# A change to a kernel

A Trainium2 kernel in raw Bass. Each change is traced through the code before it is run; then its result is given, and at the end why.

## The inputs

From the reference program:

~~~python
kernel_name = 'mk_gnn_resnorm_d1_gnn_r64_372df4'
_drawn_inputs = setup_inputs
def setup_inputs(seed: int=0):
    np.random.seed(seed)
    _w = jnp.asarray
    def _rec_inputs():
        import jax
        import jax.numpy as jnp
        _gk = jax.random.key(seed)
        x = -0.000202 + 1 * jax.random.normal(jax.random.fold_in(_gk, 1), (100000, 128), jnp.float32)
        src = jax.random.randint(jax.random.fold_in(_gk, 2), (25000,), 0, 100000, jnp.int32)
        dst = jax.random.randint(jax.random.fold_in(_gk, 3), (25000,), 0, 100000, jnp.int32)
        _o = jnp.argsort(dst, stable=True)
        src = src[_o]
        dst = dst[_o]
        edge_attr_3 = 0.00011001 + 1.00018 * jax.random.normal(jax.random.fold_in(_gk, 11), (25000, 3), jnp.float32)
        edge_weight1 = jax.random.uniform(jax.random.fold_in(_gk, 13), (25000, 1), jnp.float32, 0.0, 1)
        node_vec = jax.random.uniform(jax.random.fold_in(_gk, 14), (100000,), jnp.float32, 0.0, 0.999973)
        return (x, src, dst, edge_attr_3, edge_weight1, node_vec)
    x, src, dst, edge_attr_3, edge_weight1, node_vec = _rec_inputs()
    def _L0_gnn_setup():
        import jax, jax.numpy as jnp
        import numpy as np
        N_NODES = 50000
        N_EDGES = 25000
        HIDDEN = 128
        SPATIAL = 3
        SCORE_HIDDEN = 128
        EPS = 1e-12
        key = jax.random.key(seed)
        ks = jax.random.split(key, 12)
        s = 0.02
        return {'h': jax.random.normal(ks[0], (N_NODES, HIDDEN), dtype=jnp.float32), 'edge_index': jax.random.randint(ks[1], (2, N_EDGES), 0, N_NODES, dtype=jnp.int64), 'rel_pos': jax.random.normal(ks[2], (N_EDGES, SPATIAL), dtype=jnp.float32), 'distance': jax.random.uniform(ks[3], (N_EDGES, 1), dtype=jnp.float32), 'node_weight': jax.random.uniform(ks[4], (N_NODES,), dtype=jnp.float32), 'W1': jax.random.normal(ks[5], (2 * HIDDEN + SPATIAL + 1, SCORE_HIDDEN), dtype=jnp.float32) * s, 'b1': jnp.zeros((SCORE_HIDDEN,), dtype=jnp.float32), 'W2': jax.random.normal(ks[6], (SCORE_HIDDEN, SCORE_HIDDEN), dtype=jnp.float32) * s, 'b2': jnp.zeros((SCORE_HIDDEN,), dtype=jnp.float32), 'W3': jax.random.normal(ks[7], (SCORE_HIDDEN, 1), dtype=jnp.float32) * s, 'b3': jnp.zeros((1,), dtype=jnp.float32), 'Wv': jax.random.normal(ks[8], (HIDDEN, HIDDEN), dtype=jnp.float32) * s}
    _L0_gnn_all = _L0_gnn_setup()
    _L0_gnn_in = {k: v for k, v in _L0_gnn_all.items() if k in ('W1', 'b1', 'W2', 'b2', 'W3', 'b3', 'Wv')}
    del _L0_gnn_all
    return {'x': x, 'src': src, 'dst': dst, 'edge_attr_3': edge_attr_3, 'edge_weight1': edge_weight1, 'node_vec': node_vec, 'L0_gnn_W1': _L0_gnn_in['W1'], 'L0_gnn_b1': _L0_gnn_in['b1'], 'L0_gnn_W2': _L0_gnn_in['W2'], 'L0_gnn_b2': _L0_gnn_in['b2'], 'L0_gnn_W3': _L0_gnn_in['W3'], 'L0_gnn_b3': _L0_gnn_in['b3'], 'L0_gnn_Wv': _L0_gnn_in['Wv']}
def setup_inputs(seed=0):
    import zlib
    import numpy as np
    out = dict(_drawn_inputs(seed))
    spreads = {'L0_gnn_b1': (0.0, 2.0), 'L0_gnn_b2': (0.0, 2.0)}
    factors = {'edge_attr_3': 25.245,
     'edge_weight1': 64.0,
     'node_vec': 3.821,
     'L0_gnn_W1': 8.0,
     'L0_gnn_W2': 22.713,
     'L0_gnn_W3': 8.0}
    for name, (base, spread) in spreads.items():
        noise = np.random.default_rng([zlib.crc32(name.encode()), seed]).standard_normal(out[name].shape)
        drawn = base * np.exp(spread * noise) if base else spread * noise
        out[name] = jnp.asarray(drawn.astype(out[name].dtype))
    for name, factor in factors.items():
        out[name] = (out[name] * factor).astype(out[name].dtype)
    return out
~~~

## The kernel

This version passes the check below. Parts that the changes do not touch are left out, as marked.

~~~python
from contextlib import ExitStack
import concourse.bass as bass
from concourse import mybir
F32 = mybir.dt.float32
BF16 = mybir.dt.bfloat16
I32 = mybir.dt.int32
ALU = mybir.AluOpType
ACT = mybir.ActivationFunctionType
P = 128
N = 100000
E = 25000
H = 128
TPG = 4
GE = TPG * P
G = -(-E // GE)
EP = G * GE
XW = H + 1
BR = 16
BN = P * BR
NB = -(-N // BN)
LASTROW = N - BN
RING = 4
ITERS = -(-(G + 3) // RING) * RING
ROUNDS = ITERS // RING
AHEAD = 2
ACT_ROWS = 13
RW = H + XW
XO = 2
T = G * TPG
CH = EP // 16
ROWLEN = EP // P
BUCKET = 1024
CAP = 352
SORTW = 512
PITCH = 1024
PAD = 256
NEAR = 3
BIG = 1.0e9
STEPS = 18
EPS_LN = 1e-5
EPS_DEN = 1e-12
FAR = -1.0e38
SKIP = float(1 << 20)
MAGIC = float(0x5F3759DF)
assert ITERS % RING == 0 and NB <= G
def gnn_kernel(nc, xw, snd_nat, rcv_nat, id_nat, key_row, iota, tri, ef_t, w1, b1, w2, b2, w3, b3, wv, eye, out):
    far_d = nc.dram_tensor("far_d", (G, GE), BF16).ap()
    rec_d = nc.dram_tensor("rec_d", (EP, RW), F32).ap()
    srt_d = nc.dram_tensor("srt_d", (EP + 2, 2), F32).ap()
    buckets_d = nc.dram_tensor("buckets_d", (P, PITCH), F32).ap()
    with ExitStack() as ctx:
        def sb(name, shape, dt=F32):
            return ctx.enter_context(nc.sbuf_tensor(name, shape, dt))
        def ps(name, shape):
            return ctx.enter_context(nc.psum_tensor(name, shape, F32))
        def sem(name):
            return ctx.enter_context(nc.semaphore(name))
        ident = sb("ident", [P, P])
        nident = sb("nident", [P, P])
        ident16 = sb("ident16", [P, P], BF16)
# ... lines 61 to 96 left out
        sidx = sb("sidx", [P, RING, TPG], I32)
        hs = sb("hs", [P, RING, TPG, XW])
        rec = sb("rec", [P, RING, TPG, XW])
        back = sb("back", [P, RING, TPG, RW])
        ef = sb("ef", [4, RING, GE])
        far = sb("far", [P, RING, GE], BF16)
        res = sb("res", [P, RING, TPG, H])
        xin = sb("xin", [P, RING, BR, XW])
        xout = sb("xout", [P, XO, BR, H])
        hT = sb("hT", [P, 2, 2, GE])
# ... lines 107 to 112 left out
        def part(size):
            at[0] += size
            return shared[:, at[0] - size:at[0]]
# ... lines 116 to 121 left out
        hot16 = part(GE).bitcast(BF16).rearrange("p (r q b) -> p r q b", r=2, q=TPG)
        bucket = part(PITCH)
        counts = part(P)
        incl = part(P)
# ... lines 126 to 129 left out
        other = part(SORTW)
        pick = part(NEAR * ROWLEN).rearrange("p (n j) -> p n j", n=NEAR)
        srt = part(2 * ROWLEN).rearrange("p (j w) -> p j w", w=2)
        parts = part(3 * ROWLEN).rearrange("p (n j) -> p n j", n=3)
        bno = sb("bno", [P, T])
        junk16 = sb("junk16", [P, TPG, P])
# ... lines 136 to 141 left out
        cols = sb("cols", [P, 16])
        picki = sb("picki", [P, NEAR], I32)
        flag = sb("flag", [P, 1], I32)
        q_i = sb("q_i", [P, T], I32)
        v, yb = th1, [x1, x2]
        rden = sb("rden", [P, 2, TPG])
        st = sb("st", [P, 2, BR, 6])
        cw = sb("cw", [P, 6, BR])
        rs = sb("rs", [P, 2, 2, BR])
        p_hT = ps("p_hT", [P, 2, GE])
        p_1 = ps("p_1", [P, GE])
        p_2 = ps("p_2", [P, GE])
        p_dt = ps("p_dt", [P, 2, GE])
        p_w = ps("p_w", [P, GE])
        p_m = ps("p_m", [P, TPG, H])
        S = {n: sem(n) for n in (
            "w_in", "t_in", "far_out", "b_in", "setup", "consts_ready", "pool_turn",
            "chunk_in", "chunk_used", "slow", "rank_staged", "rank_scattered", "rank_free", "halo_ready", "halo_out",
            "hot_ready", "cnt_ready", "pos_ready", "placed_ready", "place_done", "buckets_ready", "count_row", "count_col",
            "viol", "viol_sum", "flag_ready", "bucket_out", "pick_ready", "picked", "srt_ready", "srt_out", "hot_made",
            "sorted_done", "kept", "srt_in", "srt_T", "far_ready",
            "tables_ready", "gidx_ready", "T_ready", "hT_ready", "mm1_done", "th1_ready", "x1_ready", "proj_ready", "rec_msg",
            "mm2_done", "th2_ready", "x2_ready", "s_ready", "rec_s", "rec_written",
            "ridx_ready", "sidx_ready", "sb_ready", "m_ready", "dt_ready", "pa_ready", "mT_ready",
            "v_ready", "z_ready", "agg_ready", "rden_ready", "y_done", "edge_stats", "chain2", "res_ready",
            "dense_stats", "chain1", "norm_done", "norm2_done", "dense_written")}
        hs_in = [sem(f"hs_in{r}") for r in range(RING)]
        hk_in = [sem(f"hk_in{r}") for r in range(RING)]
        ef_in = [sem(f"ef_in{r}") for r in range(RING)]
        far_in = [sem(f"far_in{r}") for r in range(RING)]
        back_in = [sem(f"back_in{r}") for r in range(RING)]
        rec_out = [sem(f"rec_out{r}") for r in range(RING)]
        hk_out = [sem(f"hk_out{r}") for r in range(RING)]
        x_in = [sem(f"x_in{r}") for r in range(RING)]
        stored = [sem(f"stored{r}") for r in range(XO)]
# ... lines 177 to 179 left out
            def __init__(self, k, u):
                self.k, self.u = k, u
                self.fixed = isinstance(k, int)
            def i(self, d=0):
                return self.k * RING + (self.u - d)
            def slot(self, d=0, n=RING):
                return (self.u - d) % n
            def live(self, d=0, count=G):
                return not self.fixed or 0 <= self.i(d) < count
        def wait(eng, s, t, d, per=1, off=0):
            if t.fixed and t.i(d) < 0:
                return
            eng.wait_ge(s, t.i(d) * per + (per + off))
        def wait_round(eng, sems, t, d, per):
            if t.fixed and t.i(d) < 0:
                return
            n = len(sems)
            eng.wait_ge(sems[t.slot(d, n)], t.k * (per * (RING // n)) + (((t.u - d) // n + 1) * per))
        def rounds(eng, body, extra=0):
            for u in range(RING):
                body(Turn(0, u))
            with eng.Fori(1, ROUNDS - 2) as k:
                for u in range(RING):
                    body(Turn(k, u))
            for k in (ROUNDS - 2, ROUNDS - 1):
                for u in range(RING):
                    body(Turn(k, u))
            for u in range(extra):
                body(Turn(ROUNDS, u))
        def column(table, g, fixed):
            return table[:, g * TPG:(g + 1) * TPG] if fixed else table[:, bass.ds(g * TPG, TPG)]
        xflat = xin[:].rearrange("p r b h -> p (r b h)")
        kb_i = xflat[:, 0:CH].bitcast(I32)
        kb = xflat[:, CH:2 * CH]
        jrow = xflat[:, 2 * CH:3 * CH]
        jm = xflat[:, 3 * CH:4 * CH]
        junk = xflat[:, 4 * CH:5 * CH]
        @block.sync
        def _(sp):
            for to, frm in ((snd_t[:], snd_nat), (rcv_t[:], rcv_nat), (idrel[:], id_nat)):
                sp.dma_start(to, frm).then_inc(S["t_in"], 16)
            for to, frm in ((ident[:], eye), (w1a[:], w1[0:H, :]), (w1b[:], w1[H:2 * H, :]), (w1c[:], w1[2 * H:, :]),
                            (w2s[:], w2), (w3s[:], w3), (wvs[:], wv), (brow[:, 0, :], b1), (brow[:, 1, :], b2),
                            (brow[:, 2, :], b3), (slot_no[:], iota[:, 0:CAP].to_broadcast((P, CAP))), (small, tri)):
                sp.dma_start(to, frm).then_inc(S["w_in"], 16)
            sp.wait_ge(S["consts_ready"], 1)
            sp.dma_start(bias3[:], bparts[:]).then_inc(S["b_in"], 16)
            sp.wait_ge(S["halo_ready"], 1)
            sp.dma_start(srt_d[0:1, :], halo[:, 0:2]).then_inc(S["halo_out"], 16)
            sp.dma_start(srt_d[EP + 1:EP + 2, :], halo[:, 2:4]).then_inc(S["halo_out"], 16)
            sp.wait_ge(S["buckets_ready"], 1)
            sp.dma_start(buckets_d, bucket).then_inc(S["bucket_out"], 16)
            sp.wait_ge(S["flag_ready"], 1)
            unfit = sp.value_load(flag[0:1, 0:1], min_val=0, max_val=1)
            with sp.If(unfit):
                sp.dma_start(jrow, iota[:, 0:CH].to_broadcast((P, CH))).then_inc(S["chunk_in"], 16)
                with sp.Fori(0, EP // CH) as c:
                    sp.wait_ge(S["chunk_used"], c + 1)
                    sp.dma_start(kb_i, key_row[:, bass.ds(c * CH, CH)].to_broadcast((P, CH))).then_inc(S["chunk_in"], 16)
                sp.wait_ge(S["sorted_done"], 1)
            def sorted_tables():
                with sp.If(unfit):
                    sp.sem_inc(S["kept"], 1)
                with sp.Else():
                    sp.wait_ge(S["srt_ready"], 1)
                    sp.dma_start(srt_d[1:EP + 1, :].rearrange("(p j) w -> p j w", p=P), srt).then_inc(S["srt_out"], 16)
                    sp.wait_ge(S["srt_out"], 16)
                sp.wait_ge(S["halo_out"], 32)
                for to, first in ((srow, 1), (nrow, 2)):
                    sp.dma_start(to[:, 0], srt_d[first:first + P * P, :].rearrange("(t p) w -> t p w", p=P)
                                 ).then_inc(S["srt_in"], 16)
                    sp.dma_start(to[0:T - P, 1], srt_d[first + P * P:first + EP, :].rearrange("(t p) w -> t p w", p=P)
                                 ).then_inc(S["srt_in"], 16)
                sp.dma_start(key_g[:], bass.AP(tensor=srt_d.tensor, offset=0, ap=[[2 * GE, G], [1, 2 * (GE + 1)]])
                             ).then_inc(S["srt_in"], 16)
            def rows_of(t, d):
                if t.fixed and t.i(d) == NB - 1:
                    return slice(LASTROW, N)
                return bass.ds(t.i(d) * BN, BN)
            def load_block(t, d):
                if not t.live(d, NB):
                    return
                if not t.fixed or t.i(d) >= RING:
                    wait(sp, S["norm_done"], t, d + RING)
                    wait(sp, S["norm2_done"], t, d + RING)
                sp.dma_start(xin[:, t.slot(d)], xw[rows_of(t, d), :].rearrange("(p r) h -> p r h", p=P)
                             ).then_inc(x_in[t.slot(d)], 16)
            def load_ef(t, d):
                if not t.live(d, G):
                    return
                wait(sp, S["mm1_done"], t, d + RING)
                sp.dma_start(ef[:, t.slot(d), :], ef_t[:, bass.ds(t.i(d) * GE, GE)]).then_inc(ef_in[t.slot(d)], 16)
            for j in range(AHEAD):
                load_block(Turn(0, j), 0)
                load_ef(Turn(0, j), 0)
            def body(t):
                if t.live(0):
                    wait_round(sp, hk_in, t, 0, 64)
                    sp.dma_start(rec_d[bass.ds(t.i() * GE, GE), 0:H].rearrange("(q p) w -> p q w", p=P),
                                 back[:, t.slot(), :, 0:H]).then_inc(hk_out[t.slot()], 16)
                if t.live(4):
                    wait(sp, S["rec_s"], t, 4)
                    wait(sp, S["rec_msg"], t, 4)
                    sp.dma_start(rec_d[bass.ds(t.i(4) * GE, GE), H:RW].rearrange("(q p) w -> p q w", p=P),
                                 rec[:, t.slot(4)]).then_inc(rec_out[t.slot(4)], 16)
                load_ef(t, -AHEAD)
                if t.live(2, NB):
                    wait(sp, S["norm_done"], t, 2)
                    wait(sp, S["norm2_done"], t, 2)
                    if t.fixed and t.i(2) == NB - 1:
                        wait_round(sp, stored, t, 3, 16)
                    sp.dma_start(out[rows_of(t, 2), :].rearrange("(p r) h -> p r h", p=P), xout[:, t.slot(2, XO)]
                                 ).then_inc(stored[t.slot(2, XO)], 16)
                load_block(t, -AHEAD)
                if t.fixed and t.i() == 2:
                    sorted_tables()
            rounds(sp, body, 1)
            for r in range(XO):
                sp.wait_ge(stored[r], 16 * len(range(r, NB, XO)))
            sp.sem_inc(S["dense_written"], 1)
            for r in range(RING):
                sp.wait_ge(rec_out[r], 16 * len(range(r, G, RING)))
                sp.wait_ge(hk_out[r], 16 * len(range(r, G, RING)))
            sp.sem_inc(S["rec_written"], 1)
            sp.wait_ge(S["far_ready"], 1)
            sp.dma_start(far_d, far_g[:]).then_inc(S["far_out"], 16)
            sp.wait_ge(S["far_out"], 16)
            def load_far(t, d):
                if not t.live(d, G):
                    return
                wait(sp, S["m_ready"], t, d + RING)
                wait(sp, S["dt_ready"], t, d + RING)
                sp.dma_start(far[:, t.slot(d), :], far_d[bass.ds(t.i(d), 1), :].to_broadcast((P, GE))
                             ).then_inc(far_in[t.slot(d)], 16)
            for j in range(AHEAD):
                load_far(Turn(0, j), 0)
            rounds(sp, lambda t: load_far(t, -AHEAD))
        @block.gpsimd
        def _(pool):
            def rows_in(to, index, sems, r):
                for q in range(TPG):
                    pool.indirect_dma_start(out=to(q), out_offset=None, in_=xw,
                                            in_offset=bass.IndirectOffsetOnAxis(ap=index(q), axis=0)).then_inc(sems[r], 16)
            def sort_moves():
                pool.wait_ge(S["bucket_out"], 16)
                pool.wait_ge(S["pick_ready"], 1)
                for n in range(NEAR):
                    pool.indirect_dma_start(out=pick[:, n, :], out_offset=None, in_=buckets_d,
                                            in_offset=bass.IndirectOffsetOnAxis(ap=picki[:, n:n + 1], axis=1)
                                            ).then_inc(S["picked"], 16)
                pool.wait_ge(S["flag_ready"], 1)
                unfit = pool.value_load(flag[0:1, 0:1], min_val=0, max_val=1)
                with pool.If(unfit):
                    pool.sem_inc(S["rank_free"], 1)
                    with pool.Fori(0, G) as g:
                        pool.wait_ge(S["rank_staged"], g + 1)
                        pool.sem_inc(S["pool_turn"], 1)
                        for q in range(TPG):
                            pool.indirect_dma_start(
                                out=srt_d, out_offset=bass.IndirectOffsetOnAxis(ap=sistage[:, q:q + 1], axis=0),
                                in_=sstage[:, q, :], in_offset=None, bounds_check=EP, oob_is_err=False
                            ).then_inc(S["rank_scattered"], 16)
                        pool.wait_ge(S["rank_scattered"], (g + 1) * (16 * TPG))
                        pool.sem_inc(S["rank_free"], 1)
                    pool.sem_inc(S["sorted_done"], 1)
            def gather(t, d):
                if not t.live(d, G):
                    return
                r = t.slot(d)
                wait(pool, S["gidx_ready"], t, d)
                wait(pool, S["T_ready"], t, d + RING)
                wait(pool, S["rec_msg"], t, d + RING)
                pool.sem_inc(S["pool_turn"], 1)
                rows_in(lambda q: hs[:, r, q, :], lambda q: gidx[:, r, TPG + q:TPG + q + 1], hs_in, r)
                wait_round(pool, hk_out, t, d + RING, 16)
                pool.sem_inc(S["pool_turn"], 1)
                rows_in(lambda q: back[:, r, q, 0:XW], lambda q: gidx[:, r, q:q + 1], hk_in, r)
            for j in range(AHEAD):
                gather(Turn(0, j), 0)
            sort_moves()
            rounds(pool, lambda t: gather(t, -AHEAD))
            def gather_back(t, d):
                if not t.live(d, G):
                    return
                r = t.slot(d)
                wait(pool, S["ridx_ready"], t, d)
                wait(pool, S["y_done"], t, d + RING, per=TPG)
                pool.sem_inc(S["pool_turn"], 1)
                for q in range(TPG):
                    pool.indirect_dma_start(
                        out=back[:, r, q, :], out_offset=None, in_=rec_d,
                        in_offset=bass.IndirectOffsetOnAxis(ap=ridx[:, r, q:q + 1], axis=0)).then_inc(back_in[r], 16)
            def scatter(t, d):
                if not t.live(d, G):
                    return
                r = t.slot(d)
                wait(pool, S["res_ready"], t, d)
                wait(pool, S["sidx_ready"], t, d)
                pool.sem_inc(S["pool_turn"], 1)
                for q in range(TPG):
                    pool.indirect_dma_start(
                        out=out, out_offset=bass.IndirectOffsetOnAxis(ap=sidx[:, r, q:q + 1], axis=0),
                        in_=res[:, r, q, :], in_offset=None, bounds_check=N - 1, oob_is_err=False
                    ).then_inc(scattered[r], 16)
            pool.wait_ge(S["rec_written"], 1)
# ... lines 385 to 387 left out
            def body2(t):
                gather_back(t, -AHEAD)
                scatter(t, 4)
# ... lines 391 to 394 left out
        def _(act):
            def sort_body(t):
                if t.live(0):
                    wait(act, S["hot_made"], t, 0)
                    wait(act, S["pos_ready"], t, 1)
                    wait(act, S["cnt_ready"], t, 1)
                    nc.scalar.activation(hot16[:, t.slot(0, 2)], hot[:, t.slot()], ACT.Copy).then_inc(S["hot_ready"], 1)
            rounds(act, sort_body)
            def dense_norm(t, d, lo, hi):
                if not t.live(d, NB):
                    return
                if lo == 0:
                    wait(act, S["chain1"], t, d, per=STEPS)
                    wait_round(act, stored, t, d + XO, 16)
                    wait_round(act, x_in, t, d, 16)
                for j in range(lo, hi):
                    ins = nc.scalar.activation(xout[:, t.slot(d, XO), j, :], xin[:, t.slot(d), j, 0:H], ACT.Identity,
                                               bias=rs[:, t.slot(d, 2), 1, j:j + 1], scale=rs[:, t.slot(d, 2), 0, j:j + 1])
                if hi == ACT_ROWS:
                    ins.then_inc(S["norm_done"], 1)
            def body(t):
                if t.live(3):
                    wait(act, S["mm2_done"], t, 3)
                    wait(act, S["x2_ready"], t, 4)
                    nc.scalar.activation(th2[:], p_2[:], ACT.Tanh, scale=0.5).then_inc(S["th2_ready"], 1)
                dense_norm(t, 2, 0, 4)
                if t.live(0):
                    wait(act, S["T_ready"], t, 0)
                    wait(act, S["mm1_done"], t, 2)
                    wait(act, S["proj_ready"], t, 2)
                    nc.scalar.activation(hT[:, t.slot(0, 2)], p_hT[:], ACT.Copy).then_inc(S["hT_ready"], 1)
                dense_norm(t, 2, 4, 9)
                if t.live(1):
                    wait(act, S["mm1_done"], t, 1)
                    wait(act, S["x1_ready"], t, 2)
                    nc.scalar.activation(th1[:], p_1[:], ACT.Tanh, scale=0.5).then_inc(S["th1_ready"], 1)
                dense_norm(t, 2, 9, ACT_ROWS)
# ... lines 432 to 448 left out
        def _(pe):
            pe.wait_ge(S["w_in"], 192)
            pe.wait_ge(S["consts_ready"], 2)
            p_cnt = p_dt[:, 0, :].rearrange("p (q b) -> p q b", q=TPG)
            p_place = p_w[:, 0:CAP]
            def sort_body(t):
# ... lines 455 to 460 left out
                if t.live(0):
                    wait(pe, S["hot_ready"], t, 0)
                    for q in range(TPG):
                        for o in range(q + 1):
                            first = t.fixed and t.i() == 0 and q == 0
                            ins = pe.matmul(p_cnt[:, q, :], before16[:] if o == q else all16[:], hot16[:, t.slot(0, 2), o, :],
                                            start=first, stop=True, skip_group_check=True)
                    ins.then_inc(S["cnt_ready"], 1)
                if t.live(1):
                    wait(pe, S["placed_ready"], t, 1)
                    for q in range(TPG):
                        first = t.fixed and t.i(1) == 0 and q == 0
                        ins = pe.matmul(p_place, hot[:, t.slot(1), q, :], placed[:, t.slot(1, 2), q, :], start=first, stop=True,
                                        skip_group_check=True)
                    ins.then_inc(S["place_done"], 1)
            rounds(pe, sort_body)
            pe.wait_ge(S["count_row"], 1)
            pe.matmul(p_1[:, 0:1], counts, ident[:, 0:1], start=True, stop=True).then_inc(S["count_col"], 1)
            pe.wait_ge(S["viol"], 1)
            pe.matmul(p_2[:, 0:1], ones[:], cols[:, 0:1], start=True, stop=True).then_inc(S["viol_sum"], 1)
            pe.wait_ge(S["b_in"], 16)
            def body(t):
                if t.live(0):
                    wait(pe, S["hT_ready"], t, 1)
                    wait_round(pe, hs_in, t, 0, 64)
                    for q in range(TPG):
                        pe.transpose(p_hT[:, 1, q * P:(q + 1) * P], hs[:, t.slot(), q, 0:H], ident[:])
                    wait_round(pe, hk_in, t, 0, 64)
                    for q in range(TPG):
                        ins = pe.transpose(p_hT[:, 0, q * P:(q + 1) * P], back[:, t.slot(), q, 0:H], ident[:])
                    ins.then_inc(S["T_ready"], 1)
                if t.live(1):
                    h = hT[:, t.slot(1, 2)]
                    wait(pe, S["hT_ready"], t, 1)
                    wait(pe, S["x1_ready"], t, 2)
                    wait_round(pe, ef_in, t, 1, 16)
                    pe.matmul(p_1[:], w1a[:], h[:, 0, :], start=True, stop=False)
                    pe.matmul(p_1[:], w1b[:], h[:, 1, :], start=False, stop=False)
                    pe.matmul(p_1[:], w1c[:], ef[:, t.slot(1), :], start=False, stop=False)
                    pe.matmul(p_1[:], bias3[:, 0, :], ones16[:], start=False, stop=True).then_inc(S["mm1_done"], 1)
                    wait(pe, S["rec_msg"], t, 2)
                    for q in range(TPG):
                        ins = pe.matmul(p_m[:, q, :], h[:, 1, q * P:(q + 1) * P], wvs[:], start=True, stop=True)
                    ins.then_inc(S["proj_ready"], 1)
                if t.live(2):
                    wait(pe, S["x1_ready"], t, 2)
                    wait(pe, S["x2_ready"], t, 3)
                    pe.matmul(p_2[:], w2h[:], x1[:], start=True, stop=False)
                    pe.matmul(p_2[:], bias3[:, 1, :], ones16[:], start=False, stop=True).then_inc(S["mm2_done"], 1)
                if t.live(3):
                    wait(pe, S["x2_ready"], t, 3)
                    wait(pe, S["rec_s"], t, 4)
                    for q in range(TPG):
                        pe.matmul(p_w[:, q:q + 1], x2[:, q * P:(q + 1) * P], w3h[:], start=True, stop=False)
                        ins = pe.matmul(p_w[:, q:q + 1], ones16[:, 0:P], bias3[:, 2, 0:1], start=False, stop=True)
                    ins.then_inc(S["s_ready"], 1)
                if t.fixed and t.i() == 3:
                    pe.wait_ge(S["srt_in"], 80)
                    for n, (row, w, to) in enumerate(((srow, 0, p_dt[:, 0, 0:T]), (nrow, 0, p_dt[:, 1, 0:T]), (srow, 1, p_dt[:, 1, T:2 * T]))):
                        pe.transpose(to[:, 0:P], row[:, 0, :, w], ident[:])
                        pe.transpose(to[:, P:T], row[0:T - P, 1, :, w], ident[0:T - P, 0:T - P]).then_inc(S["srt_T"], 1)
            rounds(pe, body, 1)
            pe.wait_ge(S["tables_ready"], 1)
            def body2(t):
                if t.live(0):
                    wait_round(pe, back_in, t, 0, 64)
                    wait(pe, S["pa_ready"], t, 1)
                    for q in range(TPG):
                        ins = pe.matmul(p_dt[:, 0, q * P:(q + 1) * P],
                                        back[:, t.slot(), q, RW - 1:RW].to_broadcast((P, P)), ident[:],
                                        start=(q == 0), stop=True, skip_group_check=True)
                    ins.then_inc(S["sb_ready"], 1)
# ... lines 533 to 557 left out
        def _(dve):
            vec = nc.vector
            count = [0]
            def link(ins, s="setup"):
                count[0] += 1
                ins.then_inc(S[s], 1)
                dve.wait_ge(S[s], count[0])
# ... lines 565 to 575 left out
            vec.tensor_scalar(ranki[:], rcv_t[:], 10, None, ALU.logical_shift_right)
            link(vec.tensor_scalar(q_i[:], rcv_t[:], BUCKET - 1, None, ALU.bitwise_and))
            vec.tensor_copy(bno[:], ranki[:])
            link(vec.tensor_scalar(comp[:], q_i[:], -float(BUCKET // 2), float(EP), ALU.add, ALU.mult))
            link(vec.tensor_tensor(comp[:], comp[:], idrel[:], ALU.add))
            vec.memset(ones16[:], 1.0)
            dve.wait_ge(S["w_in"], 192)
            vec.tensor_scalar(nident[:], ident[:], -1.0, None, ALU.mult)
            vec.tensor_copy(ident16[:], ident[:])
            vec.tensor_scalar(w2h[:], w2s[:], 0.5, None, ALU.mult)
            vec.tensor_scalar(w3h[:], w3s[:], 0.5, None, ALU.mult)
            link(vec.tensor_copy(bparts[:, 0], brow[:]))
            link(vec.tensor_tensor(brest[:, 0], brow[:], bparts[:, 0], ALU.subtract))
            link(vec.tensor_copy(bparts[:, 1], brest[:, 0]))
            link(vec.tensor_tensor(brest[:, 1], brest[:, 0], bparts[:, 1], ALU.subtract))
            link(vec.tensor_copy(bparts[:, 2], brest[:, 1]))
            link(vec.memset(cw[:], 1.0))
            link(vec.memset(cols[:], 0.0))
            link(vec.memset(cw[:, 0, 0:1], 1.0))
            vec.memset(cw[:, 0, 0:1], 1.0).then_inc(S["consts_ready"], 2)
            def copy_gidx(t, d):
                if t.live(d, G):
                    wait_round(dve, hk_in, t, d + RING, 64)
                    wait_round(dve, hs_in, t, d + RING, 64)
                    g = t.i(d)
                    at = gidx_t[:, g, :] if t.fixed else gidx_t[:, bass.ds(g, 1), :].rearrange("p a q -> p (a q)")
                    vec.tensor_copy(gidx[:, t.slot(d), :], at).then_inc(S["gidx_ready"], 1)
            for j in range(AHEAD):
                copy_gidx(Turn(0, j), 0)
            vec.memset(all16[:], 1.0)
            vec.tensor_copy(before16[:], small)
            vec.tensor_scalar(after16[:], small, -1.0, 1.0, ALU.mult, ALU.add)
            vec.memset(bucket, BIG)
            def sort_body(t):
                if t.live(0):
                    wait(dve, S["place_done"], t, RING)
                    wait(dve, S["hot_ready"], t, RING)
                    for q in range(TPG):
                        ins = vec.tensor_scalar(hot[:, t.slot(), q, :], slot_no[:, 0:P],
                                                bno[:, bass.ds(t.i() * TPG + q, 1)], None, ALU.is_equal)
                    ins.then_inc(S["hot_made"], 1)
                if t.live(1):
                    wait(dve, S["cnt_ready"], t, 1)
                    wait(dve, S["hot_made"], t, 1)
                    wait(dve, S["placed_ready"], t, 2)
                    for q in range(TPG):
# ... lines 622 to 624 left out
                if t.live(1):
                    wait(dve, S["pos_ready"], t, 1)
                    wait(dve, S["place_done"], t, 3)
                    for q in range(TPG):
                        ins = vec.tensor_scalar(placed[:, t.slot(1, 2), q, :], slot_no[:], pos[:, t.slot(1, 2), q:q + 1],
                                                comp[:, bass.ds(t.i(1) * TPG + q, 1)], ALU.is_equal, ALU.mult)
                    ins.then_inc(S["placed_ready"], 1)
            rounds(dve, sort_body)
            dve.wait_ge(S["place_done"], G)
            link(vec.tensor_copy(counts, p_dt[:, 0, 0:P]))
            dve.sem_inc(S["count_row"], 1)
            sc = {n: cols[:, m:m + 1] for m, n in enumerate(
                ("viol", "start", "end", "b0", "b1", "most", "unfit", "bk", "base", "off"))}
            link(vec.tensor_tensor_scan(incl, ones[:], counts, 0.0, ALU.mult, ALU.add))
            link(vec.tensor_scalar(sc["start"], idrel[:, 0:1], float(ROWLEN), None, ALU.mult))
            link(vec.tensor_scalar(sc["end"], sc["start"], float(ROWLEN - 1), None, ALU.add))
            link(vec.tensor_scalar(small, incl, sc["start"], None, ALU.is_le))
            link(vec.tensor_reduce(sc["b0"], small, mybir.AxisListType.X, ALU.add))
# ... lines 643 to 645 left out
            link(vec.tensor_tensor(sc["b1"], sc["b1"], sc["b0"], ALU.subtract))
            link(vec.tensor_scalar(sc["unfit"], sc["b1"], float(NEAR - 1), None, ALU.is_gt))
            link(vec.tensor_scalar(sc["most"], sc["most"], float(CAP), None, ALU.is_gt))
            link(vec.tensor_tensor(sc["viol"], sc["most"], sc["unfit"], ALU.add))
            dve.sem_inc(S["viol"], 1)
            for n in range(NEAR):
                link(vec.tensor_scalar(sc["bk"], sc["b0"], float(n), None, ALU.add))
                link(vec.scalar_tensor_tensor(out=small, in0=slot_no[:, 0:P], scalar=sc["bk"], in1=counts, op0=ALU.is_lt,
                                              op1=ALU.mult))
                link(vec.tensor_reduce(sc["base"], small, mybir.AxisListType.X, ALU.add))
                link(vec.tensor_tensor(sc["off"], sc["start"], sc["base"], ALU.subtract))
                link(vec.tensor_scalar(sc["off"], sc["off"], -float(ROWLEN + 4), float(PAD), ALU.max, ALU.add))
                link(vec.tensor_scalar(sc["off"], sc["off"], float(CAP + PAD), None, ALU.min))
                link(vec.scalar_tensor_tensor(out=sc["off"], in0=sc["bk"], scalar=float(PITCH), in1=sc["off"], op0=ALU.mult,
                                              op1=ALU.add))
                link(vec.tensor_copy(picki[:, n:n + 1], sc["off"]))
            dve.sem_inc(S["pick_ready"], 1)
            dve.wait_ge(S["viol_sum"], 1)
            link(vec.tensor_scalar(flag[:], p_2[:, 0:1], 0.5, None, ALU.is_gt))
            dve.sem_inc(S["flag_ready"], 1)
            dve.wait_ge(S["count_col"], 1)
            link(vec.tensor_scalar(other[:, 0:CAP], slot_no[:], p_1[:, 0:1], BIG, ALU.is_ge, ALU.mult))
            row = bucket[:, PAD:PAD + SORTW]
            vec.memset(other[:, SORTW * 3 // 4:], BIG)
            link(vec.tensor_tensor(row[:, 0:CAP], p_w[:, 0:CAP], other[:, 0:CAP], ALU.add))
            frm, to = row, other
            k = 2
            while k <= SORTW:
                j = k // 2
                while j:
                    wide = SORTW * 3 // 4 if k <= SORTW // 8 else SORTW
                    def halves(x, down):
                        x = x[:, 0:wide]
                        if k == SORTW:
                            w = x.rearrange("p (c two j) -> p c two j", two=2, j=j)
                            return w[:, :, 0, :], w[:, :, 1, :]
                        w = x.rearrange("p (m d k) -> p m d k", d=2, k=k)[:, :, down, :]
                        w = w.rearrange("p m (c two j) -> p m c two j", two=2, j=j)
                        return w[:, :, :, 0, :], w[:, :, :, 1, :]
                    for down in range(1 if k == SORTW else 2):
                        lo, hi = halves(frm, down)
# ... lines 687 to 693 left out
            if frm is not row:
                link(vec.tensor_copy(row, frm))
            dve.sem_inc(S["buckets_ready"], 1)
            unfit = dve.value_load(flag[0:1, 0:1], min_val=0, max_val=1)
            with dve.If(unfit):
                vec.memset(junk, 0.0).then_inc(S["chunk_used"], 1)
                per = 3 + 3 * T
                with dve.Fori(0, EP // CH) as c:
                    dve.wait_ge(S["chunk_in"], c * 16 + 32)
                    vec.tensor_copy(kb, kb_i).then_inc(S["slow"], 1)
                    dve.wait_ge(S["slow"], c * per + 1)
                    vec.memset(cw[:, 0, 1:2], 1.0)
                    with dve.Fori(0, T) as t:
                        base = c * per + t * 3 + 1
                        key = keyid[:, bass.ds(t, 1), 0]
                        vec.tensor_scalar(junk, kb, key, 0.0, ALU.is_lt, ALU.add, accum_out=cnt_lt[:, bass.ds(t, 1)])
                        vec.tensor_scalar(jm, jrow, idrel[:, bass.ds(t, 1)], None, ALU.is_lt).then_inc(S["slow"], 1)
                        dve.wait_ge(S["slow"], base + 1)
                        vec.scalar_tensor_tensor(out=junk, in0=kb, scalar=key, in1=jm, op0=ALU.is_equal, op1=ALU.mult
                                                 ).then_inc(S["slow"], 1)
                        dve.wait_ge(S["slow"], base + 2)
                        vec.tensor_reduce(cnt_eq[:, bass.ds(t, 1)], junk, mybir.AxisListType.X, ALU.add).then_inc(S["slow"], 1)
                        dve.wait_ge(S["slow"], base + 3)
                    vec.tensor_tensor(rank[:], rank[:], cnt_lt[:], ALU.add).then_inc(S["slow"], 1)
                    dve.wait_ge(S["slow"], c * per + (3 * T + 2))
                    vec.tensor_scalar(idrel[:], idrel[:], -float(CH), None, ALU.add)
                    vec.tensor_tensor(rank[:], rank[:], cnt_eq[:], ALU.add).then_inc(S["slow"], 1)
                    dve.wait_ge(S["slow"], c * per + (3 * T + 3))
                    vec.memset(cw[:, 0, 0:1], 1.0).then_inc(S["chunk_used"], 1)
                vec.tensor_copy(ranki[:], rank[:]).then_inc(S["slow"], 1)
                dve.wait_ge(S["slow"], (EP // CH) * (3 + 3 * T) + 1)
                with dve.Fori(0, G) as g:
                    with_g = bass.ds(g * TPG, TPG)
                    dve.wait_ge(S["rank_free"], g + 1)
                    vec.tensor_copy(sistage[:], ranki[:, with_g])
                    vec.tensor_copy(sstage[:], keyid[:, with_g, :]).then_inc(S["rank_staged"], 1)
            def decode():
                dve.wait_ge(S["picked"], 16 * NEAR)
                val, bq, qf, idd, t1 = srt[:, :, 0], srt[:, :, 1], parts[:, 0, :], parts[:, 1, :], parts[:, 2, :]
                link(vec.tensor_tensor(val, pick[:, 0, :], pick[:, 1, :], ALU.min))
                for n in range(2, NEAR):
                    link(vec.tensor_tensor(val, val, pick[:, n, :], ALU.min))
                for n in range(1, NEAR):
                    link(vec.tensor_scalar(pick[:, n, :], pick[:, n, :], BIG / 2, float(n), ALU.is_lt, ALU.mult))
                link(vec.tensor_tensor(bq, pick[:, 1, :], pick[:, 2, :], ALU.add))
                link(vec.tensor_scalar(bq, bq, sc["b0"], float(BUCKET), ALU.add, ALU.mult))
                link(vec.tensor_scalar(q_i[:], val, 1.0 / EP, None, ALU.mult))
                link(vec.tensor_copy(qf, q_i[:]))
                link(vec.scalar_tensor_tensor(out=idd, in0=qf, scalar=-float(EP), in1=val, op0=ALU.mult, op1=ALU.add))
                link(vec.tensor_scalar(t1, idd, 0.0, None, ALU.is_lt))
                link(vec.tensor_tensor(qf, qf, t1, ALU.subtract))
                link(vec.scalar_tensor_tensor(out=idd, in0=t1, scalar=float(EP), in1=idd, op0=ALU.mult, op1=ALU.add))
                link(vec.tensor_scalar(t1, idd, float(EP), None, ALU.is_ge))
                link(vec.tensor_tensor(qf, qf, t1, ALU.add))
                link(vec.scalar_tensor_tensor(out=t1, in0=t1, scalar=-float(EP), in1=idd, op0=ALU.mult, op1=ALU.add))
                link(vec.tensor_scalar(qf, qf, float(BUCKET // 2), None, ALU.add))
                link(vec.tensor_tensor(qf, bq, qf, ALU.add))
                link(vec.tensor_copy(srt[:, :, 0], qf))
                link(vec.tensor_copy(srt[:, :, 1], t1))
                dve.sem_inc(S["srt_ready"], 1)
            def index_tables():
                dve.wait_ge(S["srt_in"], 80)
                link(vec.tensor_tensor(far_g[:], key_g[:, 1:GE + 1, 0], key_g[:, 0:GE, 0], ALU.not_equal))
                link(vec.tensor_scalar(far_g[:], far_g[:], FAR, None, ALU.mult))
                vec.memset(cw[:, 0, 0:1], 1.0).then_inc(S["far_ready"], 1)
                dve.wait_ge(S["srt_T"], 3)
                vec.tensor_copy(id_s[:], p_dt[:, 1, T:2 * T])
                link(vec.tensor_copy(key_s[:], p_dt[:, 0, 0:T]))
                link(vec.tensor_tensor(next_s[:], key_s[:], p_dt[:, 1, 0:T], ALU.is_equal))
                link(vec.scalar_tensor_tensor(out=sidx_t[:], in0=next_s[:], scalar=SKIP, in1=key_s[:], op0=ALU.mult, op1=ALU.add))
            def chain(t, d, n, s, o, step_sem, stats_sem, gate):
                sm, dl, q, va, a, b = (cw[:, m, 0:n] for m in range(6))
                r, bi = o[:, 0, 0:n], o[:, 1, 0:n]
                ri, vi, ai = r.bitcast(I32), va.bitcast(I32), a.bitcast(I32)
                s = s[:, 0:n, :]
                def step(ins):
                    ins.then_inc(step_sem, 1)
                def after(m):
                    wait(dve, step_sem, t, d, per=STEPS, off=m - STEPS)
                wait(dve, stats_sem, t, d)
# ... lines 774 to 797 left out
            def body(t):
                def gate():
                    if t.live(3, NB):
                        wait(dve, S["norm_done"], t, 3)
                steps = iter(())
                if t.live(1, NB):
                    steps = chain(t, 1, BR, st[:, t.slot(1, 2)], rs[:, t.slot(1, 2)], S["chain1"], S["dense_stats"], gate)
                def more(n=1):
                    for _ in range(n):
                        next(steps, None)
                def stats(lo, hi):
                    if not t.live(0, NB):
                        return
                    if lo == 0:
                        wait_round(dve, x_in, t, 0, 16)
                    for j in range(lo, hi):
                        ins = vec.bn_stats(st[:, t.slot(0, 2), j, :], xin[:, t.slot(), j, 0:H])
                        if j == BR - 1:
                            ins.then_inc(S["dense_stats"], 1)
                        more()
                copy_gidx(t, -AHEAD)
                if t.live(4):
                    wait(dve, S["s_ready"], t, 4)
                    wait_round(dve, rec_out, t, 4 + RING, 16)
                    vec.tensor_copy(rec[:, t.slot(4), :, H], p_w[:, 0:TPG]).then_inc(S["rec_s"], 1)
                stats(0, 1)
                if t.live(3):
                    wait(dve, S["th2_ready"], t, 3)
                    wait(dve, S["s_ready"], t, 4)
                    vec.scalar_tensor_tensor(out=x2[:], in0=th2[:], scalar=1.0, in1=p_2[:], op0=ALU.add, op1=ALU.mult
                                             ).then_inc(S["x2_ready"], 1)
                more()
                stats(1, 10)
                if t.live(1):
                    wait(dve, S["th1_ready"], t, 1)
                    wait(dve, S["mm2_done"], t, 2)
                    vec.scalar_tensor_tensor(out=x1[:], in0=th1[:], scalar=1.0, in1=p_1[:], op0=ALU.add, op1=ALU.mult
                                             ).then_inc(S["x1_ready"], 1)
                more()
                stats(10, 13)
                if t.live(1):
                    wait(dve, S["proj_ready"], t, 1)
                    wait_round(dve, rec_out, t, 1 + RING, 16)
                    w = hs[:, t.slot(1), :, H:H + 1].to_broadcast((P, TPG, H))
                    vec.tensor_tensor(rec[:, t.slot(1), :, 0:H], p_m[:], w, ALU.mult).then_inc(S["rec_msg"], 1)
                stats(13, BR)
                if t.live(2, NB):
                    wait(dve, S["chain1"], t, 2, per=STEPS)
                    wait_round(dve, stored, t, 2 + XO, 16)
                    for j in range(ACT_ROWS, BR):
                        ins = vec.tensor_scalar(xout[:, t.slot(2, XO), j, :], xin[:, t.slot(2), j, 0:H],
                                                rs[:, t.slot(2, 2), 0, j:j + 1], rs[:, t.slot(2, 2), 1, j:j + 1],
                                                ALU.mult, ALU.add)
                    ins.then_inc(S["norm2_done"], 1)
                more(99)
                if t.fixed and t.i() == 1:
                    decode()
                if t.fixed and t.i() == 3:
                    index_tables()
# ... lines 857 to 859 left out
            vec.memset(z[:, 1, GE - 1:GE], 0.0)
            vec.memset(cw[:, 0, 0:1], 1.0).then_inc(S["tables_ready"], 1)
            def copy_ridx(t, d):
                if t.live(d, G):
                    wait_round(dve, back_in, t, d + RING, 64)
                    vec.tensor_copy(ridx[:, t.slot(d), :], column(id_s, t.i(d), t.fixed)).then_inc(S["ridx_ready"], 1)
# ... lines 866 to 872 left out
                def more(n=1):
                    for _ in range(n):
                        next(steps, None)
# ... lines 876 to 927 left out
def kernel(x, src, dst, edge_attr_3, edge_weight1, node_vec, L0_gnn_W1, L0_gnn_b1, L0_gnn_W2, L0_gnn_b2, L0_gnn_W3,
# ... lines 929 to 942 left out
    def nat(a):
        return np.ascontiguousarray(a.reshape(G * TPG, P).T)
# ... lines 945 to 964 left out
    for name, a in arrays.items():
        a = np.ascontiguousarray(a)
        feed[f"in_{name}"] = a
        args.append(nc.dram_tensor(f"in_{name}", a.shape, mb.dt.from_np(a.dtype), kind="ExternalInput").ap())
    out = nc.dram_tensor("out_rows", (N, H), mb.dt.float32, kind="ExternalOutput").ap()
# ... lines 970 to 973 left out
~~~

## The check

Each version is built for the chip and then run in the instruction-level simulator with its race detector on. The run must end, and the outputs must be finite and agree with the reference within bounds. A version can fail by a data race, a semaphore race, a deadlock, NaN or inf, wrong values, a read of memory that it has not written, or a refusal by the build. The simulator fills memory that was never written with NaN and refuses most reads of bytes that still belong to an earlier tile.

## Change 1, to the kernel above

~~~diff
--- before.py
+++ after.py
@@ -227,8 +227,6 @@
             sp.wait_ge(S["halo_ready"], 1)
             sp.dma_start(srt_d[0:1, :], halo[:, 0:2]).then_inc(S["halo_out"], 16)
             sp.dma_start(srt_d[EP + 1:EP + 2, :], halo[:, 2:4]).then_inc(S["halo_out"], 16)
-            sp.wait_ge(S["buckets_ready"], 1)
-            sp.dma_start(buckets_d, bucket).then_inc(S["bucket_out"], 16)
             sp.wait_ge(S["flag_ready"], 1)
             unfit = sp.value_load(flag[0:1, 0:1], min_val=0, max_val=1)
             with sp.If(unfit):
@@ -272,6 +270,8 @@
             for j in range(AHEAD):
                 load_block(Turn(0, j), 0)
                 load_ef(Turn(0, j), 0)
+            sp.wait_ge(S["buckets_ready"], 1)
+            sp.dma_start(buckets_d, bucket).then_inc(S["bucket_out"], 16)
             def body(t):
                 if t.live(0):
                     wait_round(sp, hk_in, t, 0, 64)
@@ -321,12 +321,6 @@
                     pool.indirect_dma_start(out=to(q), out_offset=None, in_=xw,
                                             in_offset=bass.IndirectOffsetOnAxis(ap=index(q), axis=0)).then_inc(sems[r], 16)
             def sort_moves():
-                pool.wait_ge(S["bucket_out"], 16)
-                pool.wait_ge(S["pick_ready"], 1)
-                for n in range(NEAR):
-                    pool.indirect_dma_start(out=pick[:, n, :], out_offset=None, in_=buckets_d,
-                                            in_offset=bass.IndirectOffsetOnAxis(ap=picki[:, n:n + 1], axis=1)
-                                            ).then_inc(S["picked"], 16)
                 pool.wait_ge(S["flag_ready"], 1)
                 unfit = pool.value_load(flag[0:1, 0:1], min_val=0, max_val=1)
                 with pool.If(unfit):
@@ -342,6 +336,12 @@
                         pool.wait_ge(S["rank_scattered"], (g + 1) * (16 * TPG))
                         pool.sem_inc(S["rank_free"], 1)
                     pool.sem_inc(S["sorted_done"], 1)
+                pool.wait_ge(S["bucket_out"], 16)
+                pool.wait_ge(S["pick_ready"], 1)
+                for n in range(NEAR):
+                    pool.indirect_dma_start(out=pick[:, n, :], out_offset=None, in_=buckets_d,
+                                            in_offset=bass.IndirectOffsetOnAxis(ap=picki[:, n:n + 1], axis=1)
+                                            ).then_inc(S["picked"], 16)
             def gather(t, d):
                 if not t.live(d, G):
                     return
@@ -591,8 +591,7 @@
             link(vec.tensor_copy(bparts[:, 2], brest[:, 1]))
             link(vec.memset(cw[:], 1.0))
             link(vec.memset(cols[:], 0.0))
-            link(vec.memset(cw[:, 0, 0:1], 1.0))
-            vec.memset(cw[:, 0, 0:1], 1.0).then_inc(S["consts_ready"], 2)
+            dve.sem_inc(S["consts_ready"], 2)
             def copy_gidx(t, d):
                 if t.live(d, G):
                     wait_round(dve, hk_in, t, d + RING, 64)
@@ -755,7 +754,7 @@
                 dve.wait_ge(S["srt_in"], 80)
                 link(vec.tensor_tensor(far_g[:], key_g[:, 1:GE + 1, 0], key_g[:, 0:GE, 0], ALU.not_equal))
                 link(vec.tensor_scalar(far_g[:], far_g[:], FAR, None, ALU.mult))
-                vec.memset(cw[:, 0, 0:1], 1.0).then_inc(S["far_ready"], 1)
+                dve.sem_inc(S["far_ready"], 1)
                 dve.wait_ge(S["srt_T"], 3)
                 vec.tensor_copy(id_s[:], p_dt[:, 1, T:2 * T])
                 link(vec.tensor_copy(key_s[:], p_dt[:, 0, 0:T]))
~~~

### Trace

1. Hunks in order.
 - Sync: the `buckets_ready` wait and the `buckets_d <- bucket` DMA (`bucket_out` +16) leave their place before the flag load.
 - Sync: the same pair returns after the two prologue `load_block`/`load_ef` calls, before `body`.
 - Pool: `bucket_out` and `pick_ready` waits plus three gathers into `pick` (`picked` +16 each) leave the start of `sort_moves`.
 - Pool: the same block returns after the `pool.If(unfit)` block.
 - Vector: one linked memset and one memset with `consts_ready` +2, both on `cw[:, 0, 0:1]`, become `dve.sem_inc(S["consts_ready"], 2)`.
 - Vector: the memset carrying `far_ready` becomes `dve.sem_inc(S["far_ready"], 1)`.

2. Can Sync still reach the bucket DMA on the fast path? It waits `flag_ready` 1, skips the If, then runs `Turn(0, 0)` and `Turn(0, 1)`. `load_block` waits only when `t.i(d) >= RING`; indices are 0 and 1. `load_ef` calls `wait(sp, S["mm1_done"], t, d + RING)` with i = -4 and -3, and returns early. Then `buckets_ready` 1. Vector raises `flag_ready` before its sort and `buckets_ready` after it, with `count_col`, `viol_sum` and `place_done` as its needs. None of these comes from the moved DMA. Sync gets there.

3. Does Pool meet it? Prologue gathers 0 and 1 are issued, then `flag_ready`, an untaken If, `bucket_out` 16 and `pick_ready` 1. Vector raised `pick_ready` ahead of `flag_ready`. Gathers raise `picked` to 48; `decode()` waits 16*3 = 48. Decode sits at the end of turn 1. Before it, Vector turn 0 calls `copy_gidx` for group 2, whose waits have index -2, and turn 1 calls it for group 3, index -1. Turn 1 also needs `x_in` and turn 0 groups from PE and Act, which use gathers 0 and 1 already issued before `sort_moves`. No circle through `picked`.

4. Would the slow path lock? There Sync sits in its If on `sorted_done` while the bucket DMA is still ahead. Pool now enters its If without needing `bucket_out`, so it gives `rank_free`, G turns, and `sorted_done`. Vector's slow branch needs `chunk_in` and `rank_free` only; its `picked` wait comes much later. Had only Sync's half moved, Pool would have starved; both halves moved together.

5. Is slow-path memory disturbed? `jrow`, `kb_i` and `junk` are views of `xin`; `load_block` still follows `sorted_done`. `bucket` is a part of `shared`, advanced by `at[0] += size`, distinct from `pick`, `srt` and `parts`. The base allocation of `shared` and several part lines are left out.

6. Can anything overwrite `bucket` before the later DMA reads it? After `sem_inc(S["buckets_ready"], 1)`, the printed Vector writes go to buffers such as `junk`, ranks, `cw`, `st`, `rs`, `x1`, `x2`, `rec`, `gidx`, and `xout`, and none goes to `bucket`; the sort scratch `other` is finished. The first later writes among the parts are `pick` by Pool after `bucket_out` and decode after `picked`. Phase two lies behind `tables_ready`, itself behind decode. For `buckets_d`, `pool.wait_ge(S["bucket_out"], 16)` orders the read after the full landing; 16 is the full count of this DMA, and by the Trainium skill's page on DMA only the full count means that all data landed.

7. Is `consts_ready` now too early? A bare increment runs on the sequencer, and the Trainium skill's PSUM page warns that a sequencer-only increment does not signal completion of engine work. Here the preceding statement is `link(vec.memset(cols[:], 0.0))`, which includes `dve.wait_ge(S[s], count[0])`; the engine has completed that memset. `ones16`, `nident`, `ident16`, `w2h`, `w3h` were issued earlier on Vector, whose queue is strict FIFO, and several linked operations follow them. `bparts[:, 2]` is itself linked. The value rises 0 to 2, covering Sync's 1 and PE's 2.

8. Does dropping a link disturb `setup` values? `count[0]` is a running trace counter, so each later wait is one lower together with its increment; no printed wait on `setup` uses a literal.

9. Does `cw` lose an initial value? `link(vec.memset(cw[:], 1.0))` remains and covers column 0.

10. `far_ready`: the `far_g` multiply is linked, so its write has completed before the increment. Sync waits `far_ready` 1 before `far_d <- far_g`, and no printed later instruction writes `far_g`. The removed memset wrote 1.0 into `cw` after `more(99)`; `chain` is partly left out, but losing a dummy write to scratch supplies no data it printed a need for.

11. Weighing: every moved consumer keeps its waits, and both bare increments stand behind a completed link. The riskiest new access is the late read of `bucket`, closed by Pool's `bucket_out` wait ahead of `picked` and decode; residual doubt is the unseen base of `shared`. The forecast is a pass.

Verdict before the run: it passes the check (chance of passing: 88 in 100).

### Result

The version failed with a data race.

~~~text
PsumBankConflict: PSUM bank conflict (core 0): PE WRITE(p_1) and the earlier DVE READ(p_1) both use PSUM bank 2, partitions 0-31, and nothing orders them: the earlier instruction is DVE instruction #856 and engine PE is only synchronized with DVE instructions through #855.
Prior Instruction I-3862 : DVE TensorScalarPtr wait:S[count_col]>=1 out=[dt.float32@shared_set+3968:[[7040, 128], [1, 352]]] in=[dt.float32@slot_no_set:[[352, 128], [1, 352]], dt.float32@p_1_set:[[512, 128], [1, 1]], 1000000000] op0=AluOpType.is_ge reverse0=False op1=AluOpType.mult reverse1=False apply_transpose=False is_tensor_scalar_addr=False is_scalar_tensor_tensor=False is_tensor_tensor_scan=False negate_second_output=False  update:S[setup]++1
Current Instruction I-2433 :  PE Matmult wait:S[ef_in0]>=16 out=[dt.float32@p_1_set:[[512, 128], [1, 512]]] in=[dt.float32@hT_set:[[2048, 128], [1, 512]], dt.float32@w1a_set:[[128, 128], [1, 128]]] start_tensor_calc=True stop_tensor_calc=False tile_size=(128, 128) tile_position=(0, 0) 
~~~

## Trying a fix

The message pairs PE's write of p_1, the first group's `w1a` matmul waiting ef_in0 at 16, with Vector's #856, which reads `p_1[:, 0:1]` into `other`; PE knows Vector only through #855. Before the change, Sync waited `buckets_ready` ahead of its prologue, so `load_ef` for group 0, and through `ef_in` that matmul, followed the read. Moving the wait below the prologue leaves that load behind `flag_ready` alone, which Vector raises before #856. A repair can put a signal raised after #856 before this matmul. `buckets_ready` serves: `link` has completed #856 by then. Waiting on PE directly keeps the early loads and the first transposes. The later `p_2` and `p_w` matmuls already follow `x1_ready` and `x2_ready` from Vector's main body.

~~~diff
--- before.py
+++ after.py
@@ -495,4 +495,6 @@
                     wait(pe, S["x1_ready"], t, 2)
                     wait_round(pe, ef_in, t, 1, 16)
+                    if t.fixed and t.i(1) == 0:
+                        pe.wait_ge(S["buckets_ready"], 1)
                     pe.matmul(p_1[:], w1a[:], h[:, 0, :], start=True, stop=False)
                     pe.matmul(p_1[:], w1b[:], h[:, 1, :], start=False, stop=False)
~~~

The wait falls only in turn 1, before PE's first main-body write of `p_1`, and is met only after Vector has read the bank. It can not close a circle: Vector's sort needs `place_done`, `viol_sum` and `count_col`, all issued earlier by PE. The count is 1 and nothing else changes. Group 0's projection and tanh stay behind the wait too. The remaining risk is an alias in left-out allocations or another ordering formerly carried by Sync; a pass is likely. Chance of passing: 88 in 100.

The patched version passed the check.

The run confirms that a wait for `buckets_ready` before the first `w1a` matmul satisfies the check; the patched version was not run on a chip. The patch cures the fault but orders more than needed: group 0's `p_1` matmuls, projection and tanh wait for the whole sort. A signal raised after the linked compare would suffice. "Behind `flag_ready` alone" is false: Sync also waits `consts_ready` and `halo_ready`, both before `flag_ready`. On the slow path it waits `sorted_done` too, which Pool raises only after Vector work later than #856, so the gap is on the fast path.

## Why change 1 failed

The deciding rule, on the Trainium skill's PSUM page, is that accesses of two engines to one bank and quadrant must be ordered. Sync's old wait order supplied it by way of a DMA that touches neither the bank nor the sort. On a chip an overlap raises `PSUM_COLLISION` and can give wrong reads, and an earlier matmul would replace the bucket counts. How often the timing allows it is not run.

The trace in hindsight. Step 2 is right that Sync gets through, but it left something out. It ran `load_ef` only to ask whether Sync gets through: "i = -4 and -3, and returns early". Only `wait` returns early there; `load_ef` then issues its load. The step never asked who consumes `ef_in`, nor what its arrival used to imply. Step 6 followed the later DMA's read of `bucket`, but not the loads that now run earlier than `buckets_ready`.

Step 11's "every moved consumer keeps its waits" was therefore true of the moved lines and blind to the lines they passed. Its claim that the late read of `bucket` was the riskiest new access was false: the riskiest was PE's earlier write of `p_1`.

The printed code shows the gap: `wait_round(pe, ef_in, t, 1, 16)` stands directly before the `p_1` write with `start=True`, and after the change, on the fast path, neither it nor any earlier PE wait depends on Vector work after `flag_ready`. The patched version adds one there. The deadlock findings of steps 2 and 3 and the `consts_ready` reasoning of step 7 are not contradicted by the runs. The message shows the fast path, so it does not test step 4.

To carry over. When a semaphore wait moves later on a queue, list every instruction that it moves past, a DMA or any other that raises a semaphore, and trace each one's semaphore to its consumers. One of them may carry the only order between two engines' accesses to the same memory, such as a PSUM read on Vector and PE's reuse of the bank.
